# A change to a kernel

A Trainium2 kernel in raw Bass. Each change is traced through the code before it is run; then its result is given, and at the end why.

## The inputs

From the reference program:

~~~python
kernel_name = 'mk_flamingo_gated_d2_seqx_r4_350b77'
~~~

The reference program's inputs, by name, type and shape:

~~~text
x: float32 [8, 112, 256]
ctx_1024: float32 [8, 375, 256]
g_xattn: float32 [2]
g_ffn: float32 [2]
L0_xattn_gamma_x: float32 [256]
L0_xattn_beta_x: float32 [256]
L0_xattn_gamma_l: float32 [256]
L0_xattn_beta_l: float32 [256]
L0_xattn_Wq: float32 [256, 512]
L0_xattn_Wkv: float32 [256, 1024]
L0_xattn_Wo: float32 [512, 256]
L0_ffn_gate_w: float32 [256, 8]
L0_ffn_bias: float32 [8]
L0_ffn_up_w: float32 [8, 256, 1024]
L0_ffn_up_b: float32 [8, 1024]
L0_ffn_down_w: float32 [8, 1024, 256]
L0_ffn_down_b: float32 [8, 256]
L0_ffn_sw_up: float32 [256, 1024]
L0_ffn_sb_up: float32 [1024]
L0_ffn_sw_down: float32 [1024, 256]
L0_ffn_sb_down: float32 [256]
L1_xattn_Wq: float32 [256, 256]
L1_xattn_bq: float32 [256]
L1_xattn_Wk: float32 [256, 256]
L1_xattn_bk: float32 [256]
L1_xattn_Wv: float32 [256, 256]
L1_xattn_bv: float32 [256]
L1_xattn_Wo: float32 [256, 256]
L1_xattn_bo: float32 [256]
L1_ffn_sim_matrix: float32 [256, 16]
L1_ffn_gates: float32 [16]
L1_ffn_q_proj: float32 [16, 256, 64]
L1_ffn_k_proj: float32 [16, 256, 64]
L1_ffn_v_proj: float32 [16, 256, 64]
L1_ffn_o_proj: float32 [16, 64, 256]
~~~

## The kernel

This version passes the check below. Parts that the changes do not touch are left out, as marked.

~~~python
from contextlib import ExitStack
import numpy as np
import concourse.bass as bass
from concourse import mybir
F32 = mybir.dt.float32
F32R = mybir.dt.float32r
ALU = mybir.AluOpType
ACT = mybir.ActivationFunctionType
AX = mybir.AxisListType.X
P = 128
B, TQ, D = 8, 112, 256
TK = 375
TOK = B * TQ
KC = D // P
CR = TK // 3
# ... lines 16 to 23 left out
H1, DH1 = 16, 16
E1, DH2 = 16, 64
EPS = 1e-5
GA = 5
def positive(v):
    return not isinstance(v, int) or v > 0
def hold(eng, waits_seen):
    eng.sem_inc(waits_seen, 1)
def build(nc, a, out, xs, ys):
    ctx = ExitStack()
    with ctx:
# ... lines 35 to 38 left out
        ps = ctx.enter_context(nc.psum_tensor("ps", [P, 8, 512], F32))
# ... lines 40 to 43 left out
        headmask = sb("headmask", [P, 8])
# ... lines 45 to 50 left out
        xn = sb("xn", [TQ, B, D])
        xnT = sb("xnT", [P, KC, TOK])
# ... lines 53 to 60 left out
        negmax = sb("negmax", [P, 4])
# ... lines 62 to 74 left out
        before = sb("before", [TQ, TQ])
# ... lines 76 to 89 left out
        w1 = sb("w1", [P, 4, KC, D])
        b1 = sb("b1", [P, 2, KC])
# ... lines 92 to 129 left out
        (kT, vc, vm_0, vm_1, qt, qm_1, probs1, pT1,
         ) = layout(0, [P, B, KC, TK], [CR, B, 3, D], [CR, 3, H1, 32], [CR, 3, H1, 32], [P, KC, TQ],
                    [P, H1, TQ], [TQ, 4, TK], [CR, 8, 3 * TQ])
        qm_0 = OT[:, 2:4, :].rearrange("p c q -> p (c q)").rearrange("p (h q) -> p h q", h=H1)
        vm, qm = (vm_0, vm_1), (qm_0, qm_1)
        NEAR = 5
        near = wbuf0[:, 0:NEAR * KC * TK].rearrange("p (b c k) -> p b c k", b=NEAR, c=KC)
        (far,) = layout(19024, [P, B - NEAR, KC, TK])
# ... lines 138 to 164 left out
        s_xt, s_xte = sem("xn_transposed"), sem("xnT_ready")
# ... lines 166 to 169 left out
        def ring(tag):
            return {n: sem(f"{tag}_{n}") for n in (
                "t1", "q", "k", "v", "t1e", "qe", "ke", "ve", "s", "max", "exp", "rinv",
                "norm", "pt", "pte", "pv", "ote")}
        L0, L1 = ring("l0"), ring("l1")
        s_qt = sem("l1_q_biased")
# ... lines 176 to 178 left out
        s_res1, s_stat1, s_rstd1, s_sq1, s_glog, s_glogd = (sem("l1_rows_" + n) for n in (
# ... lines 180 to 204 left out
        (s_xb, s_m, s_mx, s_qkv, s_qk, s_qkTe, s_sc, s_scm, s_nm, s_ex, s_ri, s_p2, s_p2e, s_o, s_att, s_mixd, s_mt,
         s_mte) = (sem("f_" + n) for n in (
             "xb", "qkv_products", "mix_step", "qkv_ready", "qk_transposed", "qkT_ready", "scores", "masked", "max",
             "exp", "rinv", "p_transposed", "pT_ready", "o", "att", "mixed", "mix_transposed", "mixT_ready"))
# ... lines 209 to 212 left out
        def _(sp):
# ... lines 214 to 226 left out
            small = [
                (gate[:, :], a["gate"].rearrange("(a n) -> a n", a=1).broadcast_to([P, 4])),
                (headmask[:, :], a["headmask"]), (iota[:, :], a["iota"]), (causal[:, :], a["causal"]),
# ... lines 230 to 235 left out
                (b1[:, :, :].rearrange("p a c -> p (a c)"), a["bqk"]),
# ... lines 237 to 246 left out
            for k, name in enumerate(("w1q", "w1k", "w1v", "w1o")):
                sp.dma_start(w1[:, k], a[name].rearrange("(c p) n -> p c n", p=P)).then_inc(s_w1, 16)
# ... lines 249 to 301 left out
        def _(pool):
# ... lines 303 to 320 left out
            def ctx_norm(n, p, late=False):
# ... lines 322 to 327 left out
                if positive(n - 1):
# ... lines 329 to 334 left out
            def latents(n, p):
                if positive(n - 1):
                    pool.wait_ge(L0["v"], (n - 1) * 4)
                pool.tensor_copy(kvin[p][:, :, TK:NK0], xnT[:, :, bass.ds(n * TQ, TQ)]).then_inc(s_lat, 1)
# ... lines 339 to 341 left out
            pool.wait_ge(s_xte, B)
# ... lines 343 to 359 left out
            for k in range(2):
                for b in range(B):
                    pool.indirect_dma_start(
                        out=xs, out_offset=bass.IndirectOffsetOnAxis(ap=sloti[:, k * B + b:k * B + b + 1], axis=0),
                        in_=xn[:, b, :], in_offset=None).then_inc(s_scat, 16)
# ... lines 365 to 390 left out
            def spread(n):
# ... lines 392 to 394 left out
                if n >= 2:
                    pool.wait_ge(L1["pv"], (n - 1) * 4)
                src = vc[:, n].rearrange("p j (g o d) -> p j g o d", o=2, d=DH1)
                dst = vm[n % 2].rearrange("p j (g o) d -> p j g o d", o=2)
                bias = bv[0:CR, :].rearrange("p (g o d) -> p g o d", o=2, d=DH1)
                for j in range(3):
                    for o in (0, 1):
                        ins = pool.tensor_tensor(dst[:, j, :, o, 16 * o:16 * o + 16], src[:, j, :, o, :], bias[:, :, o, :],
# ... lines 403 to 408 left out
            def norms(taken, lo, hi):
                pool.wait_ge(s_glogd, taken)
                pool.tensor_tensor(rn2[:, lo:hi], n2[:, lo:hi], phalf[0:TQ, 0:hi - lo], ALU.pow).then_inc(s_gpow, 1)
            def q_heads(n):
                if n >= 2:
                    pool.wait_ge(L1["s"], (n - 1) * H1)
                for c in range(KC):
                    pool.wait_ge(s_qt, n * KC + c + 1)
                    pool.tensor_tensor(qm[n % 2][:, 8 * c:8 * c + 8, :],
                                       qt[:, c, :].unsqueeze(1).broadcast_to([P, 8, TQ]),
                                       headmask[:, :].unsqueeze(2).broadcast_to([P, 8, TQ]), ALU.mult).then_inc(L1["qe"], 1)
# ... lines 420 to 422 left out
            for n in range(1, B):
# ... lines 424 to 429 left out
                if n == 6:
                    norms(GA, 0, GA)
            def f_rows(n):
                pool.wait_ge(s_xte, 3 * B + n + 1)
                if n >= 2:
                    pool.wait_ge(s_m, (n - 1) * 8)
                pool.tensor_copy(xb[n % 2], xnT[:, :, n * TQ:(n + 1) * TQ]).then_inc(s_xb, 1)
# ... lines 437 to 439 left out
            norms(B, GA, B)
# ... lines 441 to 443 left out
        def _(act):
            def xnT_out(k, scale, bias):
                for t in range(B):
                    act.wait_ge(s_xt, k * B + t + 1)
                    for c in range(KC):
                        src = ps[:, t, c * TQ:(c + 1) * TQ]
                        dst = xnT[:, c, t * TQ:(t + 1) * TQ]
                        if scale is None:
                            ins = act.activation(dst, src, ACT.Copy)
                        else:
                            ins = act.activation(dst, src, ACT.Identity, scale=affine[:, scale, c:c + 1],
                                                 bias=affine[:, bias, c:c + 1])
                    ins.then_inc(s_xte, 1)
            act.wait_ge(s_const, 16 * N_CONST)
            def l0_t1(n, p):
                for c in range(KC):
                    act.wait_ge(L0["t1"], n * KC + c + 1)
                    if c == 0 and positive(n - 1):
                        act.wait_ge(L0["v"], (n - 1) * 4)
                    act.activation(kvin[p][:, c, 0:TK], ps[:, l0_bank("t1", n, c), 0:TK], ACT.Identity,
                                   scale=affine[:, 0, c:c + 1], bias=affine[:, 1, c:c + 1]).then_inc(L0["t1e"], 1)
            def l0_q(n, p):
                for k in range(2):
                    act.wait_ge(L0["q"], n * 2 + k + 1)
                    if k == 0 and positive(n - 1):
                        act.wait_ge(L0["s"], (n - 1) * H0)
                    bank = l0_bank("q", n, k)
                    act.activation(qaug[p][:, 4 * k:4 * k + 4, :].rearrange("p h q -> p (h q)"),
                                   ps[:, bank, 0:4 * TQ], ACT.Copy, scale=qsign[:, 0:1]).then_inc(L0["qe"], 1)
            def l0_v(n, p, j):
                act.wait_ge(L0["v"], n * 4 + j + 1)
                if j == 0 and positive(n - 1):
                    act.wait_ge(L0["pv"], (n - 1) * H0 // 2)
                act.activation(v0[p][:, j, :], ps[0:KP0, l0_bank("v", n, j), :], ACT.Copy).then_inc(L0["ve"], 1)
            def l0_exp(n, h):
                g = n * H0 + h
                act.wait_ge(L0["max"], g + 1)
                if positive(g - 3):
                    act.wait_ge(L0["pt"], g - 3)
                act.activation(probs[:, h % 4, 0:NK0], ps[0:TQ, h % 2, 0:NK0], ACT.Exp, bias=negmax[0:TQ, h % 2:h % 2 + 1],
                               accum_out=rsum[0:TQ, h % 4:h % 4 + 1]).then_inc(L0["exp"], 1)
# ... lines 485 to 495 left out
            def l0_x(n):
                act.wait_ge(s_xt, B + n + 1)
                act.activation(xnT[:, :, n * TQ:(n + 1) * TQ],
                               ps[:, l0_bank("x", n, 0), 0:KC * TQ].rearrange("p (c q) -> p c q", c=KC), ACT.Copy)\
                   .then_inc(s_xte, 1)
            def l0_r(n):
                act.wait_ge(s_rz, n + 1)
                act.activation(rt[:, 1, n * E0:(n + 1) * E0], rt[:, 0, n * E0:(n + 1) * E0], ACT.Exp, scale=-1.0)\
                   .then_inc(s_rexp, 1)
            def l0_batch(n, p, nxt):
                for h in range(H0):
# ... lines 507 to 511 left out
                    if n == 0 and h == 6:
                        act.wait_ge(s_small, 16 * N_SMALL)
                        act.activation(tgate[:, :], gate[:, :], ACT.Tanh).then_inc(s_tanh, 1)
                        act.activation(sgate[:, :], gates[:, :], ACT.Exp, scale=-1.0).then_inc(s_sge, 1)
                    if nxt:
# ... lines 517 to 535 left out
            def sh_gelu(u):
# ... lines 537 to 540 left out
                act.activation(hs[:, u % 4, :], ps[:, u % 2, 0:4 * TQ], ACT.Gelu, bias=upb[:, m:m + 1]).then_inc(s_gelu, 1)
# ... lines 542 to 558 left out
            for i in range(NTILE):
# ... lines 560 to 562 left out
                for m in range(FM):
                    if m % 4 == 0:
                        act.wait_ge(s_eup, 2 * i + m // 4 + 1)
                    act.activation(he[:, i % 2, m, :], ps[:, 2 * (i % 2) + m // 4, (m % 4) * SLOT:(m % 4 + 1) * SLOT],
                                   ACT.Gelu, bias=bt[:, i % 3, m:m + 1]).then_inc(s_egelu, 1)
            def kv_out(n):
                for k in range(KC):
                    act.wait_ge(s_kv, 4 * n + k + 1)
                    act.activation(kT[:, n, k, :], ps[:, k, 0:TK], ACT.Identity, bias=b1[:, 1, k:k + 1]).then_inc(s_kve, 1)
                act.wait_ge(s_kv, 4 * n + 3)
                act.activation(vc[:, n, 0:2, :].rearrange("p j d -> p (j d)"), ps[0:CR, 2, :], ACT.Copy).then_inc(s_kve, 1)
                act.wait_ge(s_kv, 4 * n + 4)
# ... lines 575 to 581 stand in the diff
                kv_out(n)
                for t in L1_ROWS[n]:
                    rowsT_out(t)
            def l1_exp(n, h):
                g = n * H1 + h
                act.wait_ge(L1["max"], g + 1)
                if positive(g - 3):
# ... lines 589 to 595 stand in the diff
                if g >= 8:
                    act.wait_ge(L1["pv"], g // 4 - 1)
                act.activation(pT1[:, g % 8, :], ps[0:CR, 2, 0:3 * TQ], ACT.Copy).then_inc(s_pta, 1)
            def l1_x(n):
                act.wait_ge(s_xt, 3 * B + n + 1)
                act.activation(xnT[:, :, n * TQ:(n + 1) * TQ], ps[:, 5, 0:KC * TQ].rearrange("p (c q) -> p c q", c=KC),
                               ACT.Copy).then_inc(s_xte, 1)
                act.wait_ge(s_xte, 3 * B + n + 1)
                act.activation(xsq[:, :, n * TQ:(n + 1) * TQ], xnT[:, :, n * TQ:(n + 1) * TQ], ACT.Square)\
                   .then_inc(s_sq1, 1)
            def gate_exp(k):
# ... lines 607 to 623 stand in the diff
                if step == 1:
                    act.wait_ge(s_qk, n + 1)
                    act.activation(qkT, ps[0:DH2, 4, 0:2 * TQ].rearrange("p (a q) -> p a q", a=2), ACT.Copy)\
                       .then_inc(s_qkTe, 1)
                if step == 2:
                    act.wait_ge(s_nm, n + 1)
                    act.activation(pr2, scm, ACT.Exp, bias=am[:, 0:1], accum_out=am[:, 1:2]).then_inc(s_ex, 1)
# ... lines 631 to 638 left out
            for n in range(B):
                for step in (1, 2, 4, 7):
                    f_att(n, step)
                    if n == 1 and step == 1:
                        gate_exp(1)
        @block.vector
        def _(dve):
# ... lines 646 to 650 left out
            def ctx_stats(n, p):
                dve.wait_ge(s_cx[p], (n // 2 + 1) * 16 if isinstance(n, int) else n * 8 + (8 if p else 16))
                if positive(n):
# ... lines 654 to 669 left out
            def tile_norm(k, src, last=True):
                dve.wait_ge(s_rstd, k + 1)
                dve.wait_ge(s_stat, k + 1)
                for t in range(B):
                    ins = dve.tensor_scalar(xn[:, t, :], src[:, t, :], mv[:, t, 0:1], rstd[:, t:t + 1],
# ... lines 675 to 679 left out
            def residual(k, g, bias):
                dve.wait_ge(s_tanh, 1)
                for t in range(B):
                    dve.wait_ge(s_op, k * B + t + 1)
                    src = ps[0:TQ, t, 0:D]
                    if bias is not None:
                        link(dve.tensor_tensor(xn[:, t, :], src, bias[0:TQ, :], ALU.add))
                        src = xn[:, t, :]
# ... lines 688 to 694 left out
            tile_stats(xn)
            tile_norm(1, xn)
            ctx_stats(1, 1)
            dve.wait_ge(s_const, 16 * N_CONST)
            def l0_k(n, p, m):
                dve.wait_ge(L0["k"], n * 4 + m + 1)
                if m == 0 and positive(n - 1):
# ... lines 702 to 705 left out
                    h = 2 * m + half
                    dve.tensor_tensor(kaug[p][0:64, h, 0:NK0], src, cos_t[64 * half:64 * half + 64, :], ALU.mult)
                    ins = dve.tensor_tensor(kaug[p][64:128, h, 0:NK0], src, sin_t[64 * half:64 * half + 64, :], ALU.mult)
                ins.then_inc(L0["ke"], 1)
            def softmax_max(L, g, h, n):
# ... lines 711 to 716 stand in the diff
                dve.reciprocal(rinv[0:TQ, r:r + 1], rsum[0:TQ, r:r + 1]).then_inc(L["rinv"], 1)
                dve.wait_ge(L["rinv"], g + 1)
                dve.tensor_scalar(buf[:, r, 0:n], buf[:, r, 0:n], rinv[0:TQ, r:r + 1], None, ALU.mult)\
                   .then_inc(L["norm"], 1)
            def l0_rows(n):
# ... lines 722 to 729 left out
            def l0_norm(n):
                dve.wait_ge(s_brstd, n + 1)
                dve.tensor_scalar(xn[:, n, :], x[:, n, :], mv[:, n, 0:1], rstd[:, n:n + 1], ALU.subtract, ALU.mult)\
# ... lines 733 to 739 left out
            def l0_batch(n, p, nxt, stats):
                for h in range(H0):
                    softmax_max(L0, n * H0 + h, h, NK0)
                    if n >= 2 and h == 4:
                        l0_logits(n - 2)
                    if nxt and h >= 4:
                        l0_k(n + 1, 1 - p, h - 4)
                    if h >= 1 or positive(n):
# ... lines 748 to 764 left out
            def bc(v, n):
                return v.unsqueeze(2).broadcast_to([v.shape[0], v.shape[1], n])
            def bcm(v, m):
                return v.unsqueeze(1).broadcast_to([v.shape[0], m, v.shape[1]])
# ... lines 769 to 773 left out
            def first_largest(view, m, oh, work, iota_v, top, val, idx):
                link(dve.tensor_reduce(top, view, AX, ALU.max))
                link(dve.tensor_tensor(work, view, bc(top, m), ALU.is_lt))
                link(dve.tensor_scalar(work, work, 1000.0, None, ALU.mult))
                link(dve.tensor_tensor(work, work, iota_v, ALU.add))
                link(dve.tensor_reduce(idx, work, AX, ALU.min))
                link(dve.tensor_tensor(oh, work, bc(idx, m), ALU.is_equal))
            io8 = bcm(iota[0:TQ, 0:E0], B)
# ... lines 782 to 792 left out
            dve.tensor_tensor(wtok[:, :, 0:E0], rv(10), bc(rs1[:, 5, :], E0), ALU.mult).then_inc(s_route, 1)
# ... lines 794 to 796 left out
            link(dve.tensor_tensor(cmp7[:, :, 0:7], bc(cnt, 7), bcm(edges[:, :], E0), ALU.is_gt))
            link(dve.tensor_reduce(ex[:, 0, :], cmp7[:, :, 0:7], AX, ALU.add))
            link(dve.tensor_tensor(cmp7[:, :, :], bcm(ex[:, 0, :], E0), lower[:, :].rearrange("p (a b) -> p a b", a=E0),
                                   ALU.mult))
            link(dve.tensor_reduce(ex[:, 1, :], cmp7[:, :, :], AX, ALU.add))
            link(dve.scalar_tensor_tensor(ex[:, 2, :], ex[:, 0, :], float(SLOT), ex[:, 1, :], ALU.mult, ALU.add))
            sv = slots[:, :].rearrange("p (t e) -> p t e", t=B)
            link(dve.tensor_tensor(sv, rk[:, 0:B * E0].rearrange("p (t e) -> p t e", t=B), bcm(ex[:, 1, :], B), ALU.add))
            link(dve.tensor_tensor(rt[:, 5, :], rt[:, 4, :], slots[:, :], ALU.mult))
            link(dve.tensor_tensor(rt[:, 8, :], rt[:, 7, :], slots[:, :], ALU.mult))
            link(dve.tensor_reduce(slotf[:, 0:B], rv(5), AX, ALU.add))
            link(dve.tensor_reduce(slotf[:, B:], rv(8), AX, ALU.add))
            dve.tensor_copy(sloti[:, :], slotf[:, :]).then_inc(s_idx, 1)
            link(dve.tensor_tensor(own[:, :, :], bcm(ex[0:1, 2, :], NTILE), bc(firsts[:, :], E0), ALU.is_le))
            link(dve.tensor_reduce(ownf[:, 0:NTILE], own[:, :, :], AX, ALU.add))
# ... lines 812 to 854 left out
            def rows_norm(t):
                dve.wait_ge(s_mrstd, t // 2 + 1)
                dve.tensor_scalar(xn[:, t, :], x[:, t, :], mv[:, t, 0:1], rstd[:, t:t + 1], ALU.subtract, ALU.mult)\
                   .then_inc(s_xn, 1)
            for b in range(B):
# ... lines 860 to 863 left out
                link(dve.tensor_reduce(rs1[:, 0, b:b + 1], acc[:, b, :], AX, ALU.max, apply_absolute_value=True))
# ... lines 865 to 872 left out
                if b % 2:
                    ins.then_inc(s_mstat, 1)
                if b >= 3 and b % 2:
                    rows_norm(b - 3)
                    rows_norm(b - 2)
# ... lines 878 to 894 stand in the diff
                    dve.wait_ge(L1["pv"], g // 4 - 1)
                dve.tensor_copy(pT1[:, g % 8, :], ps[0:CR, 3, 0:3 * TQ]).then_inc(s_ptv, 1)
            def l1_rows(n):
                dve.wait_ge(s_op, B + n + 1)
                link(dve.tensor_tensor(xn[:, n, :], ps[0:TQ, 5, 0:D], bo[0:TQ, :], ALU.add))
                dve.scalar_tensor_tensor(x[:, n, :], xn[:, n, :], tgate[0:TQ, 1:2], x[:, n, :], ALU.mult, ALU.add)\
                   .then_inc(s_res1, 1)
                dve.wait_ge(s_res1, n + 1)
                link(dve.bn_stats(st6[:, n, :], x[:, n, :]))
                dve.bn_aggr(mv[:, n, :], st6[:, n, :]).then_inc(s_stat1, 1)
            def l1_norm(n):
                dve.wait_ge(s_rstd1, n + 1)
                dve.tensor_scalar(xn[:, n, :], x[:, n, :], mv[:, n, 0:1], rstd[:, n:n + 1], ALU.subtract, ALU.mult)\
                   .then_inc(s_xn, 1)
            def l1_logits(n):
                dve.wait_ge(s_glog, n + 1)
                if n == 0:
                    dve.tensor_copy(n2[:, B:], ps[0:TQ, 5, 32:32 + E1])
                dve.tensor_copy(n2[:, n:n + 1], ps[0:TQ, 5, E1:E1 + 1])
                dve.tensor_copy(g1[:, 0, n * E1:(n + 1) * E1], ps[0:TQ, 5, 0:E1]).then_inc(s_glogd, 1)
            def gate_const():
                dve.wait_ge(s_sge, 1)
                dve.wait_ge(s_gpow, 1)
                dve.tensor_scalar(sgate[:, :], sgate[:, :], 1.0, None, ALU.add)
                link(dve.tensor_scalar(n2[:, B:], rn2[:, B:], 1e-12, None, ALU.max))
                dve.reciprocal(gates[:, :], sgate[:, :])
                link(dve.reciprocal(rn2[:, B:], n2[:, B:]))
            def gate_part(part, lo, hi):
                m = hi - lo
                def gr(k):
                    return g1[:, k, lo * E1:hi * E1]
                def gv(k):
                    return gr(k).rearrange("p (b e) -> p b e", b=m)
                io16 = bcm(iota[0:TQ, :], m)
                if part == 0:
                    dve.wait_ge(s_gpow, 2 if lo == 0 else 3)
                    link(dve.tensor_scalar(n2[:, lo:hi], rn2[:, lo:hi], 1e-12, None, ALU.max))
                    link(dve.reciprocal(rn2[:, lo:hi], n2[:, lo:hi]))
                    link(dve.tensor_tensor(gv(0), gv(0), bc(rn2[:, lo:hi], E1), ALU.mult))
                    link(dve.tensor_tensor(gv(0), gv(0), bcm(rn2[:, B:], m), ALU.mult))
                    link(dve.tensor_tensor(gv(0), gv(0), bcm(gates[0:TQ, :], m), ALU.subtract))
                if part == 1:
                    first_largest(gv(0), E1, gv(4), gv(5), io16, gs[:, 0, lo:hi], None, gs[:, 1, lo:hi])
                if part == 2:
                    link(dve.scalar_tensor_tensor(gr(6), gr(4), -8.0, gr(0), ALU.mult, ALU.add))
                    first_largest(gv(6), E1, gv(7), gv(8), io16, gs[:, 2, lo:hi], None, gs[:, 3, lo:hi])
                if part == 3:
                    link(dve.tensor_tensor(gr(9), gr(4), gr(7), ALU.add))
                    link(dve.tensor_scalar(gs[:, 4, lo:hi], gs[:, 0, lo:hi], 0.0, None, ALU.is_le))
                    link(dve.tensor_tensor(gv(9), gv(9), bc(gs[:, 4, lo:hi], E1), ALU.mult))
                    link(dve.tensor_scalar(gr(10), gr(0), 0.0, None, ALU.is_gt))
                    link(dve.tensor_tensor(gr(9), gr(9), gr(10), ALU.add))
                    link(dve.tensor_scalar(gr(11), gr(0), 0.0, None, ALU.max))
                    link(dve.tensor_scalar(gs[:, 5, lo:hi], gs[:, 0, lo:hi], 0.0, None, ALU.max))
                    dve.tensor_tensor(gv(1), gv(11), bc(gs[:, 5, lo:hi], E1), ALU.subtract).then_inc(s_gz, 1)
                if part == 4:
                    dve.wait_ge(s_gexp, 1 if lo == 0 else 2)
                    link(dve.tensor_tensor(gr(3), gr(2), gr(9), ALU.mult))
                    link(dve.tensor_reduce(gs[:, 1, lo:hi], gv(3), AX, ALU.add))
                    link(dve.reciprocal(gs[:, 2, lo:hi], gs[:, 1, lo:hi]))
                    link(dve.tensor_tensor(rw[:, lo:hi, :], gv(3), bc(gs[:, 2, lo:hi], E1), ALU.mult))
            def l1_sums(n):
                dve.wait_ge(L1["exp"], (n + 1) * H1)
                if n:
                    dve.wait_ge(s_rT, n)
                dve.reciprocal(rinv1[:, :], rsum1[:, n % 2, :]).then_inc(s_rall, 1)
                dve.wait_ge(s_rall, n + 1)
                dve.tensor_copy(rwide[:, :, :], bc(rinv1[:, :], DH1)).then_inc(s_rw1, 1)
            def l1_ot(n):
                dve.wait_ge(L1["pv"], (n + 1) * 4)
                dve.wait_ge(s_rT, n + 1)
                dve.tensor_copy(rinvT[:, :], ps[:, 4, KC * TQ:2 * KC * TQ]).then_inc(s_rTe, 1)
# ... lines 967 to 996 stand in the diff
            def rwe(n, e):
                return rw[:, n, e:e + 1]
            def f_mix(n, p, g):
                dve.wait_ge(s_m, n * 8 + g + 1)
                if g:
                    dve.wait_ge(s_mx, n * 8 + g)
                for o, m in ((0, mix0), (1, mix1)):
                    src = ps[0:TQ, g % 4, o * 192:o * 192 + 192]
                    if g == 0:
                        if o == 0:
                            if positive(n):
# ... lines 1008 to 1015 left out
            def f_att(n, p, step):
                if step == 2:
# ... lines 1018 to 1021 left out
                    dve.tensor_reduce(am[:, 0:1], scm, AX, ALU.max, negate=True).then_inc(s_nm, 1)
# ... lines 1023 to 1025 left out
                if step == 5:
# ... lines 1027 to 1030 left out
                    dve.tensor_tensor(mixed, bcm(att, E1),
                                      bc(rw[:, n, :], DH2), ALU.mult)\
# ... lines 1033 to 1037 left out
            l1_logits(6)
            f_mix(0, 0, 0)
            l1_rows(7)
            for g in range(1, 4):
                f_mix(0, 0, g)
            l1_norm(7)
            for g in range(4, 8):
                f_mix(0, 0, g)
            for n in range(1, B):
                for g in range(8):
                    f_mix(n, n % 2, g)
                    if n == 1 and g == 0:
                        l1_logits(7)
                    f_att(n - 1, (n - 1) % 2, g)
                    if n == 1 and g in (3, 5, 7):
                        gate_part((g - 3) // 2, GA, B)
                    if n == 2 and g in (1, 3):
                        gate_part(3 + g // 2, GA, B)
            for g in range(8):
                f_att(7, 1, g)
                if g in (2, 3, 5):
                    f_out((2, 3, 5).index(g))
# ... lines 1060 to 1062 left out
        def _(pe):
            def T(dst, src, k):
                return pe.transpose(dst, src, ident[0:k, 0:k])
            def xn_T(k, j):
                for t in range(B):
                    pe.wait_ge(s_xn, j * B + t + 1)
                    for c in range(KC):
                        ins = T(ps[:, t, c * TQ:(c + 1) * TQ], xn[:, t, c * P:(c + 1) * P], TQ)
                    ins.then_inc(s_xt, 1)
            pe.wait_ge(s_const, 16 * N_CONST)
            def l0_t1(n, p):
                pe.wait_ge(s_hat, n + 1)
                for c in range(KC):
                    bank = l0_bank_free("t1", n, c)
                    for t in range(3):
                        ins = T(ps[:, bank, t * CR:(t + 1) * CR], hat[p][:, t, c * P:(c + 1) * P], CR)
                    ins.then_inc(L0["t1"], 1)
            def l0_bank_free(kind, n, j):
                i = L0_SEQ.index((kind, n, j))
                if i >= 3:
# ... lines 1083 to 1085 left out
                    elif was == "x":
                        pe.wait_ge(s_xte, B + m + 1)
                    elif was == "r":
# ... lines 1089 to 1092 left out
            def l0_q(n, p):
                pe.wait_ge(s_lat, n + 1)
                for k in range(2):
                    bank = l0_bank_free("q", n, k)
                    for h in range(4):
                        for c in range(KC):
                            ins = pe.matmul(ps[:, bank, h * TQ:(h + 1) * TQ], wq[:, c, 4 * k + h, :],
                                            kvin[p][:, c, TK:NK0], start=(c == 0), stop=(c == KC - 1))
# ... lines 1101 to 1119 left out
            def l0_x(n):
                pe.wait_ge(s_xn, B + n + 1)
                bank = l0_bank_free("x", n, 0)
                for c in range(KC):
                    ins = T(ps[:, bank, c * TQ:(c + 1) * TQ], xn[:, n, c * P:(c + 1) * P], TQ)
                ins.then_inc(s_xt, 1)
            def l0_r(n):
                if n == 0:
                    pe.wait_ge(s_small, 16 * N_SMALL)
                pe.wait_ge(s_xte, B + n + 1)
                bank = l0_bank_free("r", n, 0)
                for c in range(KC):
                    ins = pe.matmul(ps[0:TQ, bank, 0:E0], xnT[:, c, n * TQ:(n + 1) * TQ], gw[:, c, :],
                                    start=(c == 0), stop=(c == KC - 1))
                ins.then_inc(s_rlog, 1)
            def l0_s(n, p, h):
                g = n * H0 + h
                if h == 0:
                    pe.wait_ge(L0["qe"], (n + 1) * 2)
                    pe.wait_ge(L0["ke"], (n + 1) * 4)
                if positive(g - 1):
                    pe.wait_ge(L0["exp"], g - 1)
                pe.matmul(ps[0:TQ, h % 2, 0:NK0], qaug[p][:, h, :], kaug[p][:, h, 0:NK0], start=True, stop=True)\
                  .then_inc(L0["s"], 1)
            def l0_pt(g, h):
                pe.wait_ge(L0["norm"], g + 1)
                if positive(g - 1):
                    pe.wait_ge(L0["pte"], g - 1)
                for j in range(4):
                    ins = T(ps[0:KP0, 2 + h % 2, j * TQ:(j + 1) * TQ], probs[:, h % 4, j * KP0:(j + 1) * KP0], TQ)
                ins.then_inc(L0["pt"], 1)
            def l0_pv(n, h):
# ... lines 1152 to 1157 left out
                for j in range(4):
                    for k in (0, 1):
                        ins = pe.matmul(ps[64 * k:64 * k + 64, 4, (h // 2) * TQ:(h // 2 + 1) * TQ],
                                        v0[p][:, j, (h + k) * DH0:(h + k + 1) * DH0],
                                        pT[:, (g + k) % 4, j * TQ:(j + 1) * TQ], start=(j == 0), stop=(j == 3),
                                        tile_position=(0, 64 * k))
                ins.then_inc(L0["pv"], 1)
            def l0_batch(n, p, nxt):
                for h in range(H0):
# ... lines 1167 to 1169 left out
                    if nxt:
# ... lines 1171 to 1176 left out
                    if nxt and h >= 4:
# ... lines 1178 to 1182 left out
                    if h % 2 == 0:
                        if h >= 4:
                            l0_pv(n, h - 4)
                        elif n:
# ... lines 1187 to 1190 left out
            pe.wait_ge(s_xte, B)
# ... lines 1192 to 1197 left out
            def sh_up(u):
# ... lines 1199 to 1201 left out
                for c in range(KC):
                    ins = pe.matmul(ps[:, u % 2, 0:4 * TQ], sw_u[:, c, m * P:(m + 1) * P],
                                    xnT[:, c, half * 4 * TQ:(half + 1) * 4 * TQ], start=(c == 0), stop=(c == KC - 1))
                ins.then_inc(s_up, 1)
            def sh_down(u):
# ... lines 1207 to 1210 left out
                for t in range(4):
                    dst = ps[0:TQ, 2 + 2 * half + t // 2, (t % 2) * D:(t % 2) * D + D]
                    ins = pe.matmul(dst, hs[:, u % 4, t * TQ:(t + 1) * TQ], sw_d[:, m, :],
                                    start=(m == 0 and t % 2 == 0), stop=False, skip_group_check=True)
                    if m == FM - 1:
                        g = 4 * half + t
                        ins = pe.matmul(dst, wT[:, g * TQ:(g + 1) * TQ], dnb[:, :], start=False, stop=True,
                                        skip_group_check=True)
                ins.then_inc(s_down, 1)
            def ranks():
                pe.wait_ge(s_mask, 1)
                pe.matmul(ps[0:TQ, 6, 0:B * E0], before[:, :], rt[:, 9, :], start=True, stop=False, skip_group_check=True)
                for b in range(B):
                    m = rt[:, 9, b * E0:(b + 1) * E0].unsqueeze(1).broadcast_to([TQ, B - b, E0])
                    ins = pe.matmul(ps[0:TQ, 6, (b + 1) * E0:(B + 1) * E0].rearrange("p (t e) -> p t e", e=E0),
                                    ones[0:TQ, 0:TQ], m, start=False, stop=(b == B - 1), skip_group_check=True)
                ins.then_inc(s_rank, 1)
            def w_T(half):
# ... lines 1229 to 1231 left out
                for t in range(4):
                    ins = T(ps[0:E0 + 1, 7, t * TQ:(t + 1) * TQ], wtok[:, 4 * half + t, :], TQ)
# ... lines 1234 to 1239 left out
            pe.wait_ge(L0["exp"], B * H0)
# ... lines 1241 to 1262 left out
            def e_rows(i):
# ... lines 1264 to 1266 left out
                for c in range(KC):
                    ins = T(ps[:, 6 + i % 2, c * SLOT:(c + 1) * SLOT], xg[:, i % 3, c * P:(c + 1) * P], SLOT)
                ins.then_inc(s_xgt, 1)
            def e_up(i):
                pe.wait_ge(s_wu[i % 3], 16 * (i // 3 + 1))
                pe.wait_ge(s_xgte, i + 1)
                for m in range(FM):
                    if m % 4 == 0 and i >= 2:
                        pe.wait_ge(s_egelu, (i - 2) * FM + m + 4)
                    for c in range(KC):
                        ins = pe.matmul(ps[:, 2 * (i % 2) + m // 4, (m % 4) * SLOT:(m % 4 + 1) * SLOT],
                                        wu[i % 3][:, c, m * P:(m + 1) * P], xgT[:, i % 2, c, :],
                                        start=(c == 0 and m % 4 == 0), stop=(c == KC - 1), skip_group_check=True)
# ... lines 1280 to 1305 left out
            def kv(n):
# ... lines 1307 to 1311 left out
                for k in range(KC):
                    if n:
                        pe.wait_ge(s_kve, 4 * n - 3 + k)
                    for c in range(KC):
                        ins = pe.matmul(ps[:, k, 0:TK], w1[:, 1, c, k * P:(k + 1) * P], src[:, c, :],
                                        start=(c == 0), stop=(c == KC - 1))
                    ins.then_inc(s_kv, 1)
                for j in range(3):
                    if n and j != 1:
                        pe.wait_ge(s_kve, 4 * n - 1 + j // 2)
                    for c in range(KC):
                        ins = pe.matmul(ps[0:CR, 2 + j // 2, (j % 2) * D:(j % 2) * D + D], src[:, c, j * CR:(j + 1) * CR],
                                        w1[:, 2, c, :], start=(c == 0 and j != 1), stop=(c == KC - 1),
                                        skip_group_check=True)
                    if j:
                        ins.then_inc(s_kv, 1)
# ... lines 1328 to 1345 stand in the diff
                kv(n)
                for t in L1_ROWS[n]:
                    rows_T(t)
                if n == B - 2:
# ... lines 1350 to 1363 stand in the diff
                    pe.wait_ge((s_pta, s_ptv)[g % 2], g // 2)
                for j in range(3):
                    ins = T(ps[0:CR, 2 + h % 2, j * TQ:(j + 1) * TQ], probs1[:, h % 4, j * CR:(j + 1) * CR], TQ)
                ins.then_inc(L1["pt"], 1)
            def l1_pv(n, k):
                pe.wait_ge(s_pta, n * 8 + 2 * k + 2)
                pe.wait_ge(s_ptv, n * 8 + 2 * k + 2)
                if k == 0:
                    pe.wait_ge(s_vm, n + 1)
                    if n:
                        pe.wait_ge(L1["ote"], n)
                col = (k // 2) * TQ
# ... lines 1376 to 1387 stand in the diff
                    ins = pe.matmul(ps[0:TQ, 5, 0:D], OT[:, c, n * TQ:(n + 1) * TQ], w1[:, 3, c, :], start=(c == 0),
                                    stop=(c == KC - 1))
                ins.then_inc(s_op, 1)
            def l1_x(n):
                pe.wait_ge(s_xn, 3 * B + n + 1)
                pe.wait_ge(s_res1, n + 1)
                for c in range(KC):
                    ins = T(ps[:, 5, c * TQ:(c + 1) * TQ], xn[:, n, c * P:(c + 1) * P], TQ)
                ins.then_inc(s_xt, 1)
            def l1_g(n):
                pe.wait_ge(s_sq1, n + 1)
                if n == 0:
                    pe.wait_ge(s_gsq, 1)
                    for c in range(KC):
                        pe.matmul(ps[0:TQ, 5, 32:32 + E1], ones[:, 0:TQ], simsq[:, c, :], start=(c == 0), stop=(c == KC - 1))
                for c in range(KC):
                    pe.matmul(ps[0:TQ, 5, 0:E1], xnT[:, c, n * TQ:(n + 1) * TQ], simm[:, c, :], start=(c == 0),
                              stop=(c == KC - 1))
                for c in range(KC):
                    ins = pe.matmul(ps[0:TQ, 5, E1:E1 + 1], xsq[:, c, n * TQ:(n + 1) * TQ], ones[:, 0:1], start=(c == 0),
                                    stop=(c == KC - 1))
                ins.then_inc(s_glog, 1)
            def l1_rT(n):
                pe.wait_ge(s_rw1, n + 1)
                for c in range(KC):
# ... lines 1413 to 1439 stand in the diff
            l1_rT(7)
            l1_g(6)
            pe.wait_ge(s_pta, 8 * B)
            pe.wait_ge(s_ptv, 8 * B)
            pe.wait_ge(L1["exp"], B * H1)
            pe.wait_ge(s_wF, 32)
            def f_qkv(n, p, g):
                if g == 0:
                    pe.wait_ge(s_xb, n + 1)
                if positive(n * 8 + g - 3):
# ... lines 1450 to 1455 left out
            def f_att(n, p, step):
                if step == 1:
                    pe.wait_ge(s_qkv, n + 1)
                    if positive(n):
                        pe.wait_ge(s_mte, n)
                    hold(pe, s_seen)
                    T(ps[0:DH2, 4, 0:TQ], qkv[:, p, 0:64], TQ)
                    T(ps[0:DH2, 4, TQ:2 * TQ], qkv[:, p, 64:128], TQ).then_inc(s_qk, 1)
# ... lines 1464 to 1466 left out
                if step == 4:
                    pe.wait_ge(s_ex, n + 1)
                    T(ps[0:TQ, 6, 0:TQ], pr2, TQ).then_inc(s_p2, 1)
# ... lines 1470 to 1472 left out
                if step == 7:
                    pe.wait_ge(s_mixd, n + 1)
                    for k in range(8):
                        ins = T(ps[:, 4 + k // 4, (k % 4) * TQ:(k % 4 + 1) * TQ],
# ... lines 1477 to 1488 left out
            for g in range(8):
                f_qkv(0, 0, g)
                if g == 1:
                    l1_o(7)
                if g == 4:
                    l1_x(7)
            for n in range(1, B):
                for g in range(8):
                    f_qkv(n, n % 2, g)
                    if n == 1 and g == 0:
                        l1_g(7)
                        pe.wait_ge(s_glogd, B)
                        pe.wait_ge(L1["ote"], B)
                    f_att(n - 1, (n - 1) % 2, g)
            for g in range(8):
                f_att(7, 1, g)
                if g in (1, 2, 4, 5):
                    f_out((1, 2, 4, 5).index(g))
            for t in range(4, B):
# ... lines 1508 to 1514 stand in the diff
        seq.extend(("t1", n, c) for c in range(2))
        seq.extend(("q", n, k) for k in range(2))
        for j in range(4):
            if j == 0 and into >= 2:
# ... lines 1519 to 1522 left out
    rows(0, -1)
    for n in range(B):
        if n >= 2:
            seq.append(("x", n - 2, 0))
        if n + 1 < B:
            rows(n + 1, n)
# ... lines 1529 to 1532 left out
def l0_bank(kind, n, j):
    return 5 + L0_SEQ.index((kind, n, j)) % 3
def constants():
# ... lines 1536 to 1544 left out
    c["headmask"] = (np.arange(P)[:, None] // DH1 == np.arange(8)[None, :]).astype(np.float32)
# ... lines 1546 to 1552 left out
def kernel(**inputs):
# ... lines 1554 to 1556 left out
    def chunks(v):
        return v.reshape(KC, P).T
    wq = i["L0_xattn_Wq"].reshape(D, H0, DH0)
    arrays = {
# ... lines 1561 to 1566 left out
        "upb": np.concatenate([i["L0_ffn_sb_up"], i["L0_ffn_up_b"].reshape(-1)]).reshape((E0 + 1) * FM, P).T,
        "sw_down": i["L0_ffn_sw_down"], "sb_down": i["L0_ffn_sb_down"],
        "w1q": i["L1_xattn_Wq"].T, "w1k": i["L1_xattn_Wk"].T, "w1v": i["L1_xattn_Wv"].T, "w1o": i["L1_xattn_Wo"].T,
# ... lines 1570 to 1585 left out
~~~

## The check

Each version is built for the chip and then run in the instruction-level simulator with its race detector on. The run must end, and the outputs must be finite and agree with the reference within bounds. A version can fail by a data race, a semaphore race, a deadlock, NaN or inf, wrong values, a read of memory that it has not written, or a refusal by the build. The simulator fills memory that was never written with NaN and refuses most reads of bytes that still belong to an earlier tile.

## Change 1, to the kernel above

~~~diff
--- before.py
+++ after.py
@@ -575,7 +575,7 @@
                 act.activation(vc[:, n, 2, :], ps[0:CR, 3, 0:D], ACT.Copy).then_inc(s_kve, 1)
             def rowsT_out(t):
                 act.wait_ge(s_xt, 2 * B + t + 1)
-                act.activation(xnT[:, :, t * TQ:(t + 1) * TQ], ps[:, 4 + t % 2, 0:KC * TQ].rearrange("p (c q) -> p c q", c=KC),
+                act.activation(xnT[:, :, t * TQ:(t + 1) * TQ], ps[:, 4 + t % 2 * (t < B - 1), 0:KC * TQ].rearrange("p (c q) -> p c q", c=KC),
                                ACT.Copy).then_inc(s_xte, 1)
             act.activation(simsq[:, :, :], simm[:, :, :], ACT.Square).then_inc(s_gsq, 1)
             for n in range(B):
@@ -589,7 +589,7 @@
                     act.wait_ge(L1["pt"], g - 3)
                 if h == 0 and n >= 2:
                     act.wait_ge(s_rall, n - 1)
-                act.activation(probs1[:, h % 4, :], ps[0:TQ, h % 2, 0:TK], ACT.Exp, bias=negmax[0:TQ, h % 2:h % 2 + 1],
+                act.activation(probs1[:, h % 4, :], ps[0:TQ, S_BANKS[h % 4], 0:TK], ACT.Exp, bias=negmax[0:TQ, h % 4:h % 4 + 1],
                                accum_out=rsum1[:, n % 2, HEADS[h]:HEADS[h] + 1]).then_inc(L1["exp"], 1)
             def l1_pt(g):
                 act.wait_ge(L1["pt"], g + 1)
@@ -607,17 +607,18 @@
                 lo, hi = (0, GA * E1) if k == 0 else (GA * E1, B * E1)
                 act.wait_ge(s_gz, k + 1)
                 act.activation(g1[:, 2, lo:hi], g1[:, 1, lo:hi], ACT.Exp).then_inc(s_gexp, 1)
-            def l1_batch(n):
-                for h in range(H1):
-                    l1_exp(n, h)
-                    if h % 2 == 0 and (h >= 2 or n):
-                        l1_pt(n * H1 + h - 2)
-                    if n == 7 and h == 12:
-                        gate_exp(0)
-                    if n and h == 14:
-                        l1_x(n - 1)
+            def l1_step(n, u):
+                l1_exp(n, 2 * u)
+                if n or u:
+                    l1_pt(n * H1 + 2 * u - 2)
+                l1_exp(n, 2 * u + 1)
+                if n == 7 and u == 6:
+                    gate_exp(0)
+                if n and u == 7:
+                    l1_x(n - 1)
             for n in range(B):
-                l1_batch(n)
+                for u in range(H1 // 2):
+                    l1_step(n, u)
             l1_pt(8 * H1 - 2)
             l1_x(7)
             def f_att(n, step):
@@ -711,6 +712,10 @@
                 dve.wait_ge(L["s"], g + 1)
                 dve.tensor_reduce(negmax[0:TQ, h % 2:h % 2 + 1], ps[0:TQ, h % 2, 0:n], AX, ALU.max, negate=True)\
                    .then_inc(L["max"], 1)
+            def l1_max(n, h):
+                dve.wait_ge(L1["s"], n * H1 + h + 1)
+                dve.tensor_reduce(negmax[0:TQ, h % 4:h % 4 + 1], ps[0:TQ, S_BANKS[h % 4], 0:TK], AX, ALU.max, negate=True)\
+                   .then_inc(L1["max"], 1)
             def softmax_norm(L, g, h, buf, n):
                 dve.wait_ge(L["exp"], g + 1)
                 r = h % 4
@@ -878,17 +883,20 @@
             rows_norm(6)
             rows_norm(7)
             def l1_q(n, p):
+                dve.wait_ge(L1["q"], (n + 1) * KC)
+                if positive(n):
+                    dve.wait_ge(L1["qe"], n * KC)
                 for c in range(KC):
-                    dve.wait_ge(L1["q"], n * KC + c + 1)
-                    if positive(n):
-                        dve.wait_ge(L1["qe"], n * KC)
-                    dve.tensor_scalar(qt[:, c, :], ps[:, 6 + c, 0:TQ], b1[:, 0, c:c + 1], 0.25,
+                    dve.tensor_scalar(qt[:, c, :], ps[:, 5, (2 + c) * P:(2 + c) * P + TQ], b1[:, 0, c:c + 1], 0.25,
                                       ALU.add, ALU.mult).then_inc(s_qt, 1)
                 if n == 0:
+                    dve.wait_ge(s_qt, KC)
                     for c in range(KC):
-                        dve.wait_ge(s_qt, c + 1)
-                        dve.tensor_tensor(qm[p][:, 8 * c:8 * c + 8, :], bcm(qt[:, c, :], 8), bc(headmask[:, :], TQ),
-                                          ALU.mult).then_inc(L1["qe"], 1)
+                        for r in (0, 1):
+                            rows = slice(64 * r, 64 * r + 64)
+                            ins = dve.tensor_tensor(qm[p][rows, 8 * c + 4 * r:8 * c + 4 * r + 4, :], bcm(qt[rows, c, :], 4),
+                                                    bc(headmask[rows, 4 * r:4 * r + 4], TQ), ALU.mult)
+                        ins.then_inc(L1["qe"], 1)
             def l1_pt(g):
                 dve.wait_ge(L1["pt"], g + 1)
                 if g >= 8:
@@ -967,30 +975,32 @@
                 dve.wait_ge(s_rTe, n + 1)
                 dve.tensor_tensor(OT[:, 0:KC, n * TQ:(n + 1) * TQ], ps[:, 4, 0:KC * TQ].rearrange("p (c q) -> p c q", c=KC),
                                   rinvT[:, :].rearrange("p (c q) -> p c q", c=KC), ALU.mult).then_inc(L1["ote"], 1)
-            def l1_batch(n, p, nxt):
-                for h in range(H1):
-                    softmax_max(L1, n * H1 + h, h, TK)
-                    if nxt and h == 6:
-                        l1_q(n + 1, 1 - p)
-                    if h % 2 and (h >= 3 or n):
-                        l1_pt(n * H1 + h - 2)
-                    if n and h == 1:
-                        l1_sums(n - 1)
-                    if n and h == 4:
-                        l1_ot(n - 1)
-                    if n >= 2 and h == 2:
-                        l1_logits(n - 2)
-                    if n == 4 and h == 3:
-                        gate_const()
-                    if n == 7 and h in (3, 5, 7, 11, 14):
-                        gate_part((3, 5, 7, 11, 14).index(h), 0, GA)
-                    if n and h == 9:
-                        l1_rows(n - 1)
-                    if n and h == 12:
-                        l1_norm(n - 1)
+            def l1_step(n, u, p, nxt):
+                l1_max(n, 2 * u)
+                l1_max(n, 2 * u + 1)
+                if n or u >= 2:
+                    l1_pt(n * H1 + 2 * u - 3)
+                if n and u == 1:
+                    l1_sums(n - 1)
+                if n >= 2 and u == 2:
+                    l1_logits(n - 2)
+                if n and u == 3:
+                    l1_ot(n - 1)
+                if nxt and u == 4:
+                    l1_q(n + 1, 1 - p)
+                if n and u == 5:
+                    l1_rows(n - 1)
+                if n and u == 6:
+                    l1_norm(n - 1)
+                if n == 4 and u == 1:
+                    gate_const()
+                if n == 7 and u in (1, 2, 4, 5, 7):
+                    gate_part((1, 2, 4, 5, 7).index(u), 0, GA)
             l1_q(0, 0)
             for n in range(B):
-                l1_batch(n, n % 2, n + 1 < B)
+                for u in range(H1 // 2):
+                    l1_step(n, u, n % 2, n + 1 < B)
+            l1_pt(8 * H1 - 3)
             l1_sums(7)
             l1_pt(8 * H1 - 1)
             l1_ot(7)
@@ -1328,18 +1338,21 @@
             def rows_T(t):
                 pe.wait_ge(s_xn, 2 * B + t + 1)
                 if t >= 2:
-                    pe.wait_ge(s_xte, 2 * B + t - 1)
+                    pe.wait_ge(s_xte, 2 * B + (t - 1 if t < B - 1 else t))
                 for c in range(KC):
-                    ins = T(ps[:, 4 + t % 2, c * TQ:(c + 1) * TQ], xn[:, t, c * P:(c + 1) * P], TQ)
+                    ins = T(ps[:, 4 + t % 2 * (t < B - 1), c * TQ:(c + 1) * TQ], xn[:, t, c * P:(c + 1) * P], TQ)
                 ins.then_inc(s_xt, 1)
             def l1_q(n):
-                pe.wait_ge(s_xte, 2 * B + n + 1)
+                pe.wait_ge(s_xte, 2 * B + n + 1 if n else 2 * B + 6)
+                if n >= 3:
+                    pe.wait_ge(s_glogd, n - 2)
+                if n:
+                    pe.wait_ge(s_qt, n * KC)
                 for k in range(KC):
-                    if n:
-                        pe.wait_ge(s_qt, (n - 1) * KC + k + 1)
                     for c in range(KC):
-                        ins = pe.matmul(ps[:, 6 + k, 0:TQ], w1[:, 0, c, k * P:(k + 1) * P],
-                                        xnT[:, c, n * TQ:(n + 1) * TQ], start=(c == 0), stop=(c == KC - 1))
+                        ins = pe.matmul(ps[:, 5, (2 + k) * P:(2 + k) * P + TQ], w1[:, 0, c, k * P:(k + 1) * P],
+                                        xnT[:, c, n * TQ:(n + 1) * TQ], start=(c == 0 and k == 0), stop=(c == KC - 1),
+                                        skip_group_check=True)
                     ins.then_inc(L1["q"], 1)
             pe.wait_ge(s_w1, 64)
             for n in range(B):
@@ -1350,14 +1363,17 @@
                     l1_q(0)
             pe.wait_ge(s_kve, 4 * B)
             pe.wait_ge(s_xte, 3 * B)
-            def l1_s(n, p, h):
-                g = n * H1 + h
-                if h == 0:
+            def l1_s(n, p, u):
+                g = n * H1 + 2 * u
+                if u == 0:
                     pe.wait_ge(L1["qe"], (n + 1) * KC)
-                if positive(g - 1):
-                    pe.wait_ge(L1["exp"], g - 1)
-                pe.matmul(ps[0:TQ, h % 2, 0:TK], qm[p][:, HEADS[h], :], kT[:, n, HEADS[h] // 8, :], start=True, stop=True)\
-                  .then_inc(L1["s"], 1)
+                if g >= 4:
+                    pe.wait_ge(L1["exp"], g - 2)
+                for r in (0, 1):
+                    h = HEADS[2 * u + r]
+                    pe.matmul(ps[0:TQ, S_BANKS[(2 * u + r) % 4], 0:TK], qm[p][64 * r:64 * r + 64, h, :],
+                              kT[64 * r:64 * r + 64, n, h // 8, :], start=True, stop=True,
+                              tile_position=(64 * r, 0)).then_inc(L1["s"], 1)
             def l1_pt(g, h):
                 pe.wait_ge(L1["exp"], g + 1)
                 if g >= 2:
@@ -1376,12 +1392,15 @@
                 for j in range(3):
                     for i in range(4):
                         g = n * H1 + 4 * k + i
-                        ins = pe.matmul(ps[32 * i:32 * i + 32, 4, col:col + TQ], vm[n % 2][:, j, HEADS[4 * k + i], :],
+                        h = HEADS[4 * k + i]
+                        q = 32 * (h % 8 // 2)
+                        ins = pe.matmul(ps[q:q + 32, 4, col:col + TQ], vm[n % 2][:, j, h, :],
                                         pT1[:, g % 8, j * TQ:(j + 1) * TQ], start=(j == 0 and k % 2 == 0),
-                                        stop=(j == 2 and k % 2 == 1), tile_position=(0, 32 * i))
+                                        stop=(j == 2 and k % 2 == 1), tile_position=(0, q))
                 ins.then_inc(L1["pv"], 1)
             def l1_o(n):
                 pe.wait_ge(L1["ote"], n + 1)
+                pe.wait_ge(s_qt, min(n + 3, B) * KC)
                 if n:
                     pe.wait_ge(s_glogd, n)
                 for c in range(KC):
@@ -1413,27 +1432,33 @@
                     ins = T(ps[:, 4, (KC + c) * TQ:(KC + c + 1) * TQ],
                             rwide[:, 8 * c:8 * c + 8, :].rearrange("p h d -> p (h d)"), TQ)
                 ins.then_inc(s_rT, 1)
-            def l1_batch(n, p, nxt):
-                for h in range(H1):
-                    l1_s(n, p, h)
-                    if n >= 2 and h == 1:
-                        l1_g(n - 2)
-                    if nxt and h == 4:
-                        l1_q(n + 1)
-                    if n and h == 7:
-                        l1_o(n - 1)
-                    if n and h == 14:
-                        l1_x(n - 1)
-                    if h >= 2 or n:
-                        l1_pt(n * H1 + h - 2, (h - 2) % 16)
-                    if h % 4 == 2:
-                        if h >= 6:
-                            l1_pv(n, (h - 6) // 4)
-                        elif n:
-                            l1_pv(n - 1, 3)
-                            l1_rT(n - 1)
+            def l1_step(n, u, p, nxt):
+                g = n * H1 + 2 * u
+                l1_s(n, p, u)
+                if u % 2 == 0:
+                    if u >= 4:
+                        l1_pv(n, u // 2 - 2)
+                    elif n:
+                        l1_pv(n - 1, u // 2 + 2)
+                if n and u == 2:
+                    l1_rT(n - 1)
+                if n >= 2 and u == 1:
+                    l1_g(n - 2)
+                if n or u >= 2:
+                    l1_pt(g - 3, (g - 3) % H1)
+                if n or u:
+                    l1_pt(g - 2, (g - 2) % H1)
+                if nxt and u == 3:
+                    l1_q(n + 1)
+                if n and u == 5:
+                    l1_o(n - 1)
+                if n and u == 7:
+                    l1_x(n - 1)
             for n in range(B):
-                l1_batch(n, n % 2, n + 1 < B)
+                for u in range(H1 // 2):
+                    l1_step(n, u, n % 2, n + 1 < B)
+            l1_pv(7, 2)
+            l1_pt(8 * H1 - 3, 13)
             l1_pt(8 * H1 - 2, 14)
             l1_pt(8 * H1 - 1, 15)
             l1_pv(7, 3)
@@ -1508,7 +1533,8 @@
                 f_out(t)
 N_CONST, N_W0, N_SMALL, N_FILL = 5, 3, 18, 8
 L1_ROWS = ((), (), (0,), (1, 2), (3, 4), (5, 6), (7,), ())
-HEADS = [8 * c + 2 * i + o for c in range(2) for o in range(2) for i in range(4)]
+HEADS = [8 * c + 2 * i + o for c in range(2) for o in range(2) for i in (0, 2, 1, 3)]
+S_BANKS = (0, 1, 6, 7)
 def l0_sequence():
     seq = []
     def rows(n, into):
~~~

### Trace

1. Hunks in order.
   - ACT `rowsT_out`: t=7 moves from bank 5 to bank 4.
   - ACT `l1_exp`: scores come from `S_BANKS[h % 4]` (banks 0, 1, 6, 7), with `negmax` column `h % 4`.
   - ACT `l1_step`: 8 steps of two heads replace 16 trips.
   - DVE `l1_max`: same banks and columns.
   - DVE `l1_q`: reads bank 5, columns 256 and 384; for n=0 it builds `qm` in half-row blocks.
   - DVE `l1_step`: side work is re-timed.
   - PE `rows_T`, `l1_q`: t=7 goes to bank 4; q products go to bank 5 with new waits.
   - PE `l1_s`: two row tiles, K=64, per step.
   - PE `l1_pv`: partition q = 32*(h%8//2).
   - PE `l1_o`: a new wait on `s_qt`.
   - PE `l1_step`: new order and tail.
   - `HEADS` is permuted; `S_BANKS` is new.

2. Rows and the first q. `4 + t % 2 * (t < B - 1)` gives bank 4 for t=7 on both PE and ACT. PE waits `2 * B + t` = 23 there, so row 6 has left bank 4; for t=6 it waits 21, so row 4 has left. `l1_q(0)` follows row 7 and waits 2B+6 = 22, so row 5, the last tenant of bank 5, is out. Bank 4 is next written by `l1_pv`, behind `pe.wait_ge(s_xte, 3 * B)`. The bank hand-over is closed.

3. Head layout. `HEADS` = 0,4,2,6, 1,5,3,7, 8,12,10,14, 9,13,11,15. Pair u=0 is heads 0 and 4: rows 0–15 and 64–79, in halves r=0 and r=1. Pair u=3 is 3 and 7, rows 48–63 and 112–127. The last pair is 11 and 15, the same halves with c=1. Each K=64 slice contains its head's rows, the rest masked to zero. For n=0 the block `8*c+4*r` to `+4` on rows 64r is exactly what `l1_s` reads, so the unwritten half is never read. Both DVE inputs start on partition 64r, the same quadrant. For n≥1 `q_heads` writes all 128 rows.

4. Row tiles and banks. Do the two tiles write one bank? The Trainium skill's PSUM page says different row tiles must not share a bank at once. Pair u uses (0,1) or (6,7), so each tile has its own; operands start at partition 64r, matching `tile_position=(64*r, 0)`.

5. Score reuse. `l1_s` with g≥4 waits `exp` ≥ g−2, so heads g−4 and g−3 are through exp, and exp followed their max. For g=4: exp≥2, heads 0 and 1, banks 0 and 1. For g=126: exp≥124, heads 122 and 123. `negmax` column h%4 is rewritten only after `s` of that pair, hence after exp of g−4. For g<4, banks 0 and 1 are released by `s_kve` 4B; banks 6 and 7 had their earlier readers before the old q writes of `l1_q(0)`, which added no bank wait.

6. Bank 5 is now shared: can PE meet a reader? Order in batch n is `l1_g(n-2)`, `l1_q(n+1)`, `l1_o(n-1)`, `l1_x(n-1)`.
   - `l1_g(n-2)` waits `s_sq1`, after ACT's copy of x(n−2).
   - `l1_q(m)` waits `s_glogd` ≥ m−2; for m=n+1 that covers logits(n−2). It also waits `s_qt` ≥ m*KC. For m=2 no logits product exists yet.
   - `l1_o(m)` waits `s_qt` ≥ min(m+3,8)*2: in batch 1, 6, so q(2) is read; in batch 6 and later 16, so q(7) is read.
   - `l1_x` waits `s_res1`, after `l1_rows` read the bank.
   Every reader is ordered.

7. Written bits in bank 5. k=0,c=0 starts and clears the bank over all four quadrants. k=1,c=0 has start False, but its columns 384–495 have clear bits, so it overwrites, then c=1 adds. Nothing else enters the bank between. Finished data in the other columns keeps its bytes. Columns end at 496, below 512.

8. Transposes. PE step u issues heads 2u−3 and 2u−2: step 1 gives 0, step 2 gives 1,2, step 0 of the next batch gives 13,14. The last step gives 123,124; the tail gives 125,126,127. ACT evacuates 2u−2 and finally 126; DVE 2u−3 and finally 125,127: 64 each. PE's pt(2u−3) waits `s_ptv` ≥ u−2, reached at DVE step u−1; pt(2u−2) waits `s_pta` ≥ u−1, reached at ACT step u−1. ACT exp(2u+1) needs head 2u−3 transposed, which PE does in step u on an exp from step u−2. No cycle.

9. PV. At u=4, pv(n,0) needs heads 0–3, transposed by step 3 and evacuated by ACT step 2 and DVE step 3. At u=0, pv(n−1,2) needs 8–11; DVE took 11 in step 7. At u=2, pv(n−1,3) needs 12–15; DVE takes 15 at step 1. `pT1` reuse: head 12 at ACT step 7 waits pv≥2, and pv(0,1) is at PE step 6; head 21 at DVE batch 1 step 4 waits 4, and pv(0,3) is at step 2. The quadrant of head h is h%8//2, and k even and odd cover the same four quadrants, so start and accumulate match.

10. Bank 4. rT(n−1) at u=2 follows pv(n−1,3) and waits `s_rw1` from DVE u=1. DVE's `l1_ot` at u=3 waits pv and rT. pv(n,0) at u=4 waits `ote`. `rsum1` reuse keeps its `s_rall` wait.

11. Side waits. `l1_o` at u=5 needs DVE `l1_q` at u=4, which needs PE q at u=3 and `q_heads(n)`, due before `l1_s(n,0)`. Rows u=5, norm u=6, x u=7, g in the next batch u=1: forward only. Gate part 3 at u=5 feeds `gate_exp(0)` at ACT u=6, then part 4 at u=7. `gate_const` at batch 4 u=1 now precedes logits(2); it reads only the column copied by logits(0) in batch 2. The Pool call that raises `s_gpow` first is left out; `norms(GA, 0, GA)` needs logits(4), from batch 6, before batch 7.

12. Weighing. The riskiest new access is q in bank 5 beside o, x and logits. It is closed by `pe.wait_ge(s_qt, min(n + 3, B) * KC)` and `pe.wait_ge(s_glogd, n - 2)`. Remaining doubt lies with the unseen Pool order and builder acceptance of the row tiles. The forecast is a pass.

Verdict before the run: it passes the check (chance of passing: 83 in 100).

### Result

The version passed the check. It also gave the right result on a Trainium2 chip.

## Why change 1 passed

A near version deadlocked:

~~~text
DeadlockException: Deadlock detected!
simulate(): machine quiescent with 11 timeline(s) still parked — deadlock:
  Core 0: DVE waits for PE, PE waits for DVE.
  The program has branches, so an instruction said to be still to come may never run.
  Core 0: DVE is stuck at I-4585 (TensorReduce, kernel.py:717): l1_s (Sem150) is 24 and must be >= 25. PE I-8476 (Matmult, kernel.py:1374) would add 1, but comes 5 instructions after I-8470, where PE is stuck; 103 more instructions would add to it.
[cut]
~~~

From that version to this one:

~~~diff
--- before.py
+++ after.py
@@ -1345,6 +1345,6 @@
             def l1_q(n):
                 pe.wait_ge(s_xte, 2 * B + n + 1 if n else 2 * B + 6)
-                if n >= 2:
-                    pe.wait_ge(s_glogd, n - 1)
+                if n >= 3:
+                    pe.wait_ge(s_glogd, n - 2)
                 if n:
                     pe.wait_ge(s_qt, n * KC)
~~~

The q product and the gate logits now share PSUM bank 5. PE's `l1_q(n + 1)` must therefore wait for the logits to be read, but only for logits that DVE can read without further scores.

In batch n, PE runs `l1_g(n - 2)` at u=1 and `l1_q(n + 1)` at u=3. DVE runs `l1_logits(n - 2)` at u=2, bringing `s_glogd` to n-1. For m = n+1, `pe.wait_ge(s_glogd, n - 2)` asks for m-2 = n-1: the newest logits in the bank, and already within reach.

The near version asked for m-1 = n, from m >= 2. In batch 1, `l1_q(2)` asked for 1, but `l1_logits(0)` comes in batch 2.

The message fits. By batch 1 u=3, PE has issued 16 + 8 = 24 score products. DVE stops with `l1_s` at 24 needing 25, its first maximum at u=4. The next score matmul stands 5 instructions behind I-8470. That I-8470 is the `s_glogd` wait is likely; the message does not name its semaphore.

The rule comes from the code: an in-order PE queue must not wait for a DVE step that itself needs later PE scores.

The trace in hindsight. The forecast was right. Step 6 decided it: `l1_q(m)` waits for m-2, which covers logits(n-2), and no logits product precedes q(2). That shows the wait is strong enough. The other half, that DVE can supply the count in time, was not traced: step 11 follows q, o, rows, norm and x, but not `s_glogd` into `l1_q`. DVE's u=2 before PE's u=3 closes it.

One clause of step 11 is false as worded: `gate_const` does not read only the column copied by logits(0). It reads `sgate` and `rn2[:, B:]`, and overwrites `n2[:, B:]`, the copied columns, before it reads them back. Its conclusion stands, since `l1_logits(2)` touches none of these. 

Step 5 on earlier readers of banks 6 and 7 rested on left-out lines and the old q writes. Step 11 on Pool's `q_heads` calls and the first `s_gpow` did too. The pass settles these doubts, and builder acceptance of the row tiles, for the simulator; the separate chip run gave the right result.

To carry over. When a product moves into a PSUM bank shared with another result, check each new wait both ways: that it covers the bank's newest unread result, and that the other engine reaches that count without needing work queued behind the wait.
